# A change to a kernel

A Trainium2 kernel in Tile for eight cores. Each change is traced through the code before it is run; then its result is given, and at the end why.

## The inputs

From the reference program:

~~~python
kernel_name = 'mk_seq_postln_d1_jaxref_r4_e660eb'
~~~

The reference program's inputs, by name, type and shape, before any split over the cores:

~~~text
L0_attn_x: bfloat16 [4, 1024, 256]
L0_attn_norm_scale: bfloat16 [256]
L0_attn_w_in: bfloat16 [256, 1024]
L0_attn_conv_w: bfloat16 [4, 1, 512]
L0_attn_conv_b: bfloat16 [512]
L0_attn_A_log: bfloat16 [512, 16]
L0_attn_D: bfloat16 [512]
L0_attn_w_xproj: bfloat16 [512, 48]
L0_attn_w_dt: bfloat16 [16, 512]
L0_attn_b_dt: bfloat16 [512]
L0_attn_w_out: bfloat16 [512, 256]
L0_ffn_norm_weight: bfloat16 [256]
L0_ffn_router_w: bfloat16 [8, 256]
L0_ffn_sw1: bfloat16 [256, 1024]
L0_ffn_sb1: bfloat16 [1024]
L0_ffn_sw2: bfloat16 [1024, 256]
L0_ffn_sb2: bfloat16 [256]
L0_ffn_ew1: bfloat16 [8, 256, 1024]
L0_ffn_eb1: bfloat16 [8, 1024]
L0_ffn_ew2: bfloat16 [8, 1024, 256]
L0_ffn_eb2: bfloat16 [8, 256]
~~~

## The kernel

This version passes the check below.

~~~python
import contextlib
import concourse.tile as tile
import concourse.bass as bass
from concourse import mybir
from concourse.kernels.custom_comms.mesh import (
    tile_mesh_allgather_device,
    tile_mesh_alltoall_device,
)
BF = mybir.dt.bfloat16
F32 = mybir.dt.float32
FR = mybir.dt.float32r
A = mybir.AluOpType
F = mybir.ActivationFunctionType
AX = mybir.AxisListType
GROUPS = [list(range(8))]
T = 256
NCH = 4
NB = T // 128
EARLY = [8, 0, 1, 2]
LATE = [3, 4, 5, 6, 7]
EORDER = [8, 0, 1, 2, 3, 4, 5, 6, 7]
def input_shard_spec():
    return {
        "L0_attn_A_log": ("core_a", None),
        "L0_attn_D": ("core_a",),
        "L0_attn_b_dt": ("core_a",),
        "L0_attn_w_dt": (None, "core_a"),
    }
def kernel(tc, ins, outs):
    nc = tc.nc
    V, S, G, PE = nc.vector, nc.scalar, nc.gpsimd, nc.tensor
    P = lambda n: ins["L0_attn_" + n].ap()
    Q = lambda n: ins["L0_ffn_" + n].ap()
    out = outs[0]
    pid = nc.sync.partition_id()
    b = nc.sync.snap(pid % 4)
    h = nc.sync.snap(pid // 4)
    hoff = nc.sync.snap(h * 256)
    ooff = nc.sync.snap(256 - h * 256)
    with contextlib.ExitStack() as st:
        pool = lambda name, bufs, **k: st.enter_context(tc.tile_pool(name=name, bufs=bufs, **k))
        cst = pool("cst", 1)
        dram = pool("dram", 2, space=bass.MemoryType.DRAM)
        ps = pool("ps", 1, space=bass.MemoryType.PSUM)
        sb = pool("sb", 2)
        frcm = tc.tile_pool(name="frp", bufs=1)
        frp = frcm.__enter__()
        st.enter_context(tc.manual_schedule(engines={getattr(mybir.EngineType, e) for e in ("Activation", "SP", "PE", "DVE", "Pool")}))
        W = lambda shape: ps.tile(shape, F32, name="w", tag="w", bufs=4)
        dma = nc.sync.dma_start
        col = lambda ap: ap.rearrange("(k p) -> p k", p=128)
        x_sb = frp.tile([128, 8, 256], BF, name="x_sb")
        xv = P("x")[bass.ds(b, 1), :, :].rearrange("o (n p) d -> p (o n) d", p=128)
        dma(out=x_sb[:, 0:2, :], in_=xv[:, 0:2, :])
        w_in = P("w_in").rearrange("(k p) c -> p k c", p=128)
        win_sb = frp.tile([128, 2, 768], BF, name="win_sb")
        dma(out=win_sb[:, :, 0:256], in_=w_in[:, :, bass.ds(hoff, 256)])
        cw = P("conv_w").rearrange("k o c -> o k c")
        cwb = frp.tile([128, 4, 512], BF, name="cwb")
        dma(out=cwb[:, :, 0:256], in_=cw[:, :, bass.ds(hoff, 256)].broadcast_to([128, 4, 256]))
        ns_bf = frp.tile([128, 2], BF, name="ns_bf")
        dma(out=ns_bf[:], in_=col(P("norm_scale")))
        alog_bf = frp.tile([128, 2, 16], BF, name="alog_bf")
        dma(out=alog_bf[:], in_=P("A_log").rearrange("(k p) n -> p k n", p=128))
        dma(out=win_sb[:, :, 256:512], in_=w_in[:, :, bass.ds(ooff, 256)])
        dma(out=cwb[:, :, 256:512], in_=cw[:, :, bass.ds(ooff, 256)].broadcast_to([128, 4, 256]))
        cb_bf = frp.tile([128, 4], BF, name="cb_bf")
        dma(out=cb_bf[:, 0:2], in_=col(P("conv_b")[bass.ds(hoff, 256)]))
        dma(out=cb_bf[:, 2:4], in_=col(P("conv_b")[bass.ds(ooff, 256)]))
        wx_bf = frp.tile([128, 4, 48], BF, name="wx_bf")
        wxp = P("w_xproj")
        dma(out=wx_bf[:, 0:2, :], in_=wxp[bass.ds(hoff, 256), :].rearrange("(k p) n -> p k n", p=128))
        dma(out=wx_bf[:, 2:4, :], in_=wxp[bass.ds(ooff, 256), :].rearrange("(k p) n -> p k n", p=128))
        dma(out=x_sb[:, 2:8, :], in_=xv[:, 2:8, :])
        wdt_bf = frp.tile([16, 256], BF, name="wdt_bf")
        dma(out=wdt_bf[:], in_=P("w_dt"))
        bdt_bf = frp.tile([128, 2], BF, name="bdt_bf")
        dma(out=bdt_bf[:], in_=col(P("b_dt")))
        d_bf = frp.tile([128, 2], BF, name="d_bf")
        dma(out=d_bf[:], in_=col(P("D")))
        dma(out=win_sb[:, :, 512:768], in_=w_in[:, :, bass.ds(nc.sync.snap(hoff + 512), 256)])
        identf = cst.tile([128, 128], F32, name="identf")
        G.memset(identf[:], 1.0)
        neghalf = cst.tile([128, 8], F32, name="neghalf")
        G.memset(neghalf[:], -0.5)
        G.affine_select(out=identf[:], in_=identf[:], compare_op=A.is_equal, fill=0.0, base=0, pattern=[[-1, 128]], channel_multiplier=1)
        ident = cst.tile([128, 128], FR, name="ident")
        V.tensor_copy(ident[:], identf[:])
        iota8 = cst.tile([128, 8], F32, name="iota8")
        G.iota(iota8[:], pattern=[[1, 8]], base=0, channel_multiplier=0, allow_small_or_imprecise_dtypes=True)
        zero = cst.tile([128, 8], F32, name="zero")
        G.memset(zero[:], 0.0)
        def f32of(src, shape, name, eng=G, dt=F32):
            t = cst.tile(shape, dt, name=name)
            eng.tensor_copy(t[:], src[:])
            return t
        hnT = frp.tile([128, 2, 3 + 1024], FR, name="hnT")
        for k in range(2):
            G.tensor_copy(hnT[:, k, 0:3], zero[:, 0:3])
        ss = cst.tile([128, 8], F32, name="ss")
        rr = cst.tile([128, 8], F32, name="rr")
        ns = cst.tile([128, 2], F32, name="ns")
        def square(i):
            junk = frp.tile([128, 256], BF, name="junk", bufs=1)
            S.activation(junk[:], x_sb[:, i, :], F.Square, accum_out=ss[:, i : i + 1])
        def rsq(j0, j1):
            G.tensor_scalar(ss[:, j0:j1], ss[:, j0:j1], 1.0 / 256, 1e-5, A.mult, A.add)
            G.tensor_tensor(rr[:, j0:j1], ss[:, j0:j1], neghalf[:, 0 : j1 - j0], A.pow)
        hns = {}
        def mkhn(i, eng):
            hns[i] = frp.tile([128, 256], FR, name="hn", bufs=2)
            eng.tensor_scalar(hns[i][:], x_sb[:, i, :], rr[:, i : i + 1], 1.0, A.mult, A.mult)
        pts = {}
        def hnmm(i):
            if i % 2 == 0:
                pts[i // 2] = W([128, 2, 256])
            pt = pts[i // 2]
            for k in range(2):
                PE.matmul(pt[:, k, 128 * (i % 2) : 128 * (i % 2) + 128], hns[i][:, 128 * k : 128 * k + 128], ident[:], start=True, stop=True)
        def hnev(i0, act):
            for k in range(2):
                o = hnT[:, k, 3 + 128 * i0 : 3 + 128 * i0 + 256]
                if act:
                    S.activation(o, pts[i0 // 2][:, k, :], F.Copy, scale=ns[:, k : k + 1])
                else:
                    V.tensor_scalar(o, pts[i0 // 2][:, k, :], ns[:, k : k + 1], None, A.mult)
        wk = frp.tile([128, 2, 4, 512], FR, name="wk")
        def build_wk(g, k, eng):
            sl = slice(128 * g, 128 * g + 128)
            eng.tensor_tensor(wk[:, k, :, sl], win_sb[:, k, None, sl].broadcast_to([128, 4, 128]), cwb[:, :, sl], A.mult)
        square(0)
        square(1)
        rsq(0, 2)
        an = cst.tile([128, 2, 16], F32, name="an")
        S.activation(an[:], alog_bf[:], F.Exp)
        build_wk(0, 1, G)
        mkhn(0, V)
        mkhn(1, V)
        hnmm(0)
        hnmm(1)
        build_wk(0, 0, V)
        V.tensor_copy(ns[:], ns_bf[:])
        hnev(0, True)
        V.tensor_scalar(an[:], an[:], -1.0, None, A.mult)
        build_wk(1, 0, V)
        build_wk(1, 1, V)
        build_wk(2, 1, G)
        build_wk(2, 0, V)
        cb = f32of(cb_bf, [128, 4], "cb", V)
        build_wk(3, 0, V)
        build_wk(3, 1, G)
        wx = f32of(wx_bf, [128, 4, 48], "wx", V, dt=FR)
        wdt = f32of(wdt_bf, [16, 256], "wdt", V, dt=FR)
        bdt = f32of(bdt_bf, [128, 2], "bdt", V)
        df = f32of(d_bf, [128, 2], "df")
        diagD = cst.tile([128, 2, 128], FR, name="diagD")
        for k in range(2):
            G.tensor_scalar(diagD[:, k, :], identf[:], df[:, k : k + 1], 1.0, A.mult, A.mult)
        wres = frp.tile([128, 2, 256], FR, name="wres")
        carry = [[cst.tile([128, 16], F32, name=f"carry{p}{g}") for g in range(2)] for p in range(2)]
        L = {"w": {}}
        def load_expert(e, pl):
            pl = pl["late"] if isinstance(pl, dict) else pl
            t1 = pl.tile([128, 2, 1024], BF, name=f"w1_{e}", bufs=1)
            s1 = Q("sw1") if e == 8 else Q("ew1")[e]
            dma(out=t1[:], in_=s1.rearrange("(k p) n -> p k n", p=128))
            t2 = pl.tile([128, 8, 256], BF, name=f"w2_{e}", bufs=1)
            s2 = Q("sw2") if e == 8 else Q("ew2")[e]
            dma(out=t2[:], in_=s2.rearrange("(k p) n -> p k n", p=128))
            L["w"][e] = (t1, t2)
        ch = {j: {} for j in range(NCH)}
        def conv(j, half):
            c = ch[j]
            t0 = j * T
            if half == 0:
                x = c["xs"] = sb.tile([128, 2, T], FR, name="xs", bufs=3)
            else:
                x = c["xo"] = frp.tile([128, 2, T], FR, name="xo", bufs=1)
            pc = c["pc", half] = W([128, 2, T])
            for g in range(2):
                i = 0
                gg = 2 * half + g
                for k in range(2):
                    for tap in range(4):
                        PE.matmul(pc[:, g, :], wk[:, k, tap, 128 * gg : 128 * gg + 128], hnT[:, k, t0 + tap : t0 + tap + T], start=i == 0, stop=i == 7)
                        i += 1
        def silu(j, half, g):
            c = ch[j]
            S.activation(c["xo" if half else "xs"][:, g, :], c["pc", half][:, g, :], F.Silu, bias=cb[:, 2 * half + g : 2 * half + g + 1])
        def convres(j):
            c = ch[j]
            t0 = j * T
            res = sb.tile([128, 2, T], F32, name="res", bufs=3)
            pc = W([128, 2, T])
            for g in range(2):
                for k in range(2):
                    PE.matmul(pc[:, g, :], wres[:, k, 128 * g : 128 * g + 128], hnT[:, k, t0 + 3 : t0 + 3 + T], start=k == 0, stop=k == 1)
            S.activation(res[:], pc[:], F.Silu)
            c["res"] = res
        def proj(j):
            c = ch[j]
            xg = lambda g: (c["xs"] if g < 2 else c["xo"])[:, g % 2, :]
            pp = W([48, T])
            for g in range(4):
                PE.matmul(pp[:], wx[:, g, :], xg(g), start=g == 0, stop=g == 3)
            pr = sb.tile([48, T], FR, name="pr", bufs=2)
            S.activation(pr[:], pp[:], F.Copy)
            pb = W([128, NB, 16])
            for tb in range(NB):
                for g in range(4):
                    PE.matmul(pb[:, tb, :], xg(g)[:, 128 * tb : 128 * tb + 128], wx[:, g, 16:32], start=g == 0, stop=g == 3)
            bT = sb.tile([128, NB, 16], F32, name="bT", bufs=3)
            S.activation(bT[:], pb[:], F.Copy)
            cd = dram.tile([16, T], F32, name="cd", bufs=4)
            dma(out=cd[:], in_=pr[32:48, :].bitcast(F32))
            c["pr"], c["bT"], c["cd"] = pr, bT, cd
        def delta(j):
            c = ch[j]
            pd = W([128, 2, T])
            for g in range(2):
                PE.matmul(pd[:, g, :], wdt[:, 128 * g : 128 * g + 128], c["pr"][0:16, :], start=True, stop=True)
            dl = sb.tile([128, 2, T], F32, name="dl", bufs=3)
            for g in range(2):
                S.activation(dl[:, g, :], pd[:, g, :], F.Softplus, bias=bdt[:, g : g + 1])
            c["dl"] = dl
        def umul(j):
            c = ch[j]
            u = c["u"] = sb.tile([128, 2, T], FR, name="u", bufs=1)
            V.tensor_tensor(u[:], c["dl"][:], c["xs"][:].bitcast(F32), A.mult)
        def utrans(j):
            c = ch[j]
            pu = c["pu"] = W([128, NB, 2, 128])
            for tb in range(NB):
                for g in range(2):
                    PE.matmul(pu[:, tb, g, :], c["u"][:, g, 128 * tb : 128 * tb + 128], ident[:], start=True, stop=True)
        def uevac(j, act):
            c = ch[j]
            uT = c["uT"] = sb.tile([128, NB, 2, 128], FR, name="uT", bufs=2)
            if act:
                S.activation(uT[:], c["pu"][:], F.Copy)
            else:
                V.tensor_copy(uT[:], c["pu"][:])
        def mkdiag(j, n0, eng=G):
            c = ch[j]
            r = []
            for tb in range(NB):
                dg = sb.tile([128, 4, 128], FR, name="dg", bufs=4)
                eng.tensor_tensor(dg[:], identf[:, None, :].broadcast_to([128, 4, 128]), c["bT"][:, tb, n0 : n0 + 4, None].broadcast_to([128, 4, 128]), A.mult)
                r.append(dg)
            c["dg", n0] = r
        def bcast(j, n0):
            t = sb.tile([128, 4, T], F32, name="cbc", bufs=3)
            dma(out=t[:], in_=ch[j]["cd"][n0 : n0 + 4, :][None].broadcast_to([128, 4, T]))
            ch[j]["cb", n0] = t
        NQ = 8 * NCH
        qd = lambda s: (s // 8, 4 * ((s % 8) // 2), s % 2)
        def q_exp(s, half):
            j, n0, g = qd(s)
            c = ch[j]
            for n in range(n0 + 2 * half, n0 + 2 * half + 2):
                a = sb.tile([128, T], F32, name="a", bufs=16)
                S.activation(a[:], c["dl"][:, g, :], F.Exp, scale=an[:, g, n : n + 1])
                c["a", g, n] = a
        def ub_half(q):
            j, n0, g = qd(q // 2)
            c = ch[j]
            m = q % 2
            ub = ps.tile([128, 2, T], F32, name="ub", tag="ub", bufs=3)
            for tb in range(NB):
                PE.matmul(ub[:, :, 128 * tb : 128 * tb + 128], c["uT"][:, tb, g, :], c["dg", n0][tb][:, 2 * m : 2 * m + 2, :], start=True, stop=True)
            c["ub", n0, g, m] = ub
        def q_scan(s, half):
            j, n0, g = qd(s)
            c = ch[j]
            if half == 0:
                c["ht"] = sb.tile([128, 4, T], F32, name="ht", bufs=2)
            ht = c["ht"]
            for n in range(2 * half, 2 * half + 2):
                init = 0.0 if j == 0 else carry[(j - 1) % 2][g][:, n0 + n : n0 + n + 1]
                V.tensor_tensor_scan(ht[:, n, :], c["a", g, n0 + n][:], c["ub", n0, g, half][:, n % 2, :], init, A.mult, A.add)
        def q_hc(s):
            j, n0, g = qd(s)
            c = ch[j]
            ht = c["ht"]
            if j < NCH - 1:
                V.tensor_copy(carry[j % 2][g][:, n0 : n0 + 4], ht[:, :, T - 1])
            hc = sb.tile([128, 4, T], FR, name="hc", bufs=3)
            G.tensor_tensor(hc[:], ht[:], c["cb", n0][:], A.mult)
            c["hc", n0, g] = hc
        def q_sum(s):
            j, n0, g = qd(s)
            c = ch[j]
            if n0 == 0:
                if g == 0:
                    c["y"] = ps.tile([128, 2, T], F32, name="y", tag="y", bufs=1)
                PE.matmul(c["y"][:, g, :], diagD[:, g, :], c["xs"][:, g, :], start=g == 0, stop=False, skip_group_check=True)
            hc = c["hc", n0, g]
            for n in range(4):
                PE.matmul(c["y"][:, g, :], ident[:], hc[:, n, :], start=False, stop=n0 + n == 15, skip_group_check=True)
        def gate(j):
            c = ch[j]
            osd = sb.tile([128, 8, 2, T // 8], FR, name="osend", bufs=1)
            V.tensor_tensor(
                osd[:].rearrange("p s g i -> p g s i"),
                c["y"][:].rearrange("p g (s i) -> p g s i", s=8),
                c["res"][:].rearrange("p g (s i) -> p g s i", s=8),
                A.mult,
            )
            c["recv"] = sb.tile([128, 2, 8, T // 8], FR, name="recv", bufs=1)
            tile_mesh_alltoall_device(tc, c["recv"][:], osd[:], "R p S g i -> S p g R i", replica_groups=GROUPS)
        def ln_stats(src):
            stt = sb.tile([128, 6], F32, name="bst")
            V.bn_stats(stt[:], src[:])
            mv = sb.tile([128, 2], F32, name="bmv")
            V.bn_aggr(mv[:], stt[:])
            return mv
        def inv_std(mv):
            ve = sb.tile([128, 1], F32, name="bve")
            G.tensor_scalar(ve[:], mv[:, 1:2], 1.0, 1e-5, A.mult, A.add)
            rs = sb.tile([128, 1], F32, name="brs")
            G.tensor_tensor(rs[:], ve[:], neghalf[:, 0:1], A.pow)
            return rs
        def f_wout(s):
            recv = ch[s["j"]]["recv"]
            po = s["po"] = W([128, 256])
            rv = recv[:].rearrange("p g (h b) i -> p h g (b i)", h=2)
            for hh in range(2):
                for g in range(2):
                    PE.matmul(po[:], rv[:, hh, g, :], wout[:, 2 * hh + g, :], start=hh + g == 0, stop=hh + g == 2)
        def f_ln(s):
            y1 = s["y1"] = sb.tile([128, 256], F32, name="y1", bufs=1)
            V.scalar_tensor_tensor(y1[:], x_own[:, s["j"], :], 2.0, s["po"][:], A.mult, A.add)
            mv = s["mv"] = ln_stats(y1)
            rs = s["rs"] = inv_std(mv)
            t1 = sb.tile([128, 1], F32, name="lt1")
            G.tensor_tensor(t1[:], mv[:, 1:2], rs[:], A.mult)
            t2 = sb.tile([128, 1], F32, name="lt2")
            G.tensor_tensor(t2[:], t1[:], rs[:], A.mult)
            t3 = sb.tile([128, 1], F32, name="lt3")
            G.tensor_scalar(t3[:], t2[:], 1.0, 1e-8, A.mult, A.add)
            t4 = sb.tile([128, 1], F32, name="lt4")
            G.tensor_tensor(t4[:], t3[:], neghalf[:, 0:1], A.pow)
            rs2 = s["rs2"] = sb.tile([128, 1], F32, name="lt5")
            G.tensor_tensor(rs2[:], t4[:], rs[:], A.mult)
        def f_nm(s):
            nm = s["nm"] = sb.tile([128, 256], FR, name="nm", bufs=1)
            V.tensor_scalar(nm[:], s["y1"][:], s["mv"][:, 0:1], s["rs2"][:], A.subtract, A.mult)
            x1 = s["x1"] = sb.tile([128, 256], F32, name="x1", bufs=1)
            V.tensor_scalar(x1[:], s["y1"][:], s["mv"][:, 0:1], s["rs"][:], A.subtract, A.mult)
        def f_tr(s):
            pt = s["pt"] = W([128, 2, 128])
            for k in range(2):
                PE.matmul(pt[:, k, :], s["nm"][:, 128 * k : 128 * k + 128], ident[:], start=True, stop=True)
        def f_nmr(s):
            s["nmr"] = sb.tile([128, 2, 128], FR, name="nmr", bufs=1)
            for k in range(2):
                S.activation(s["nmr"][:, k, :], s["pt"][:, k, :], F.Copy, scale=nw[:, k : k + 1])
        def f_nmb(s):
            s["nmb"] = sb.tile([128, 2, 128], BF, name="nmb", bufs=2)
            V.tensor_copy(s["nmb"][:], s["nmr"][:].bitcast(F32))
        def f_router(s):
            pl = s["pl"] = W([128, 8])
            for k in range(2):
                PE.matmul(pl[:], s["nmr"][:, k, :], rw[:, k, :], start=k == 0, stop=k == 1)
        def f_lg(s):
            lg = s["lg"] = sb.tile([128, 8], F32, name="lg")
            V.tensor_scalar(lg[:], s["pl"][:], -1.0, 85.0, A.mult, A.min)
        def f_ex(s):
            ex = s["ex"] = sb.tile([128, 8], F32, name="ex")
            S.activation(ex[:], s["lg"][:], F.Exp)
        def f_top(s):
            pr1 = sb.tile([128, 8], F32, name="pr1")
            V.tensor_scalar(pr1[:], s["ex"][:], 1.0, None, A.add)
            prb = sb.tile([128, 8], F32, name="prb")
            V.reciprocal(prb[:], pr1[:])
            m8 = sb.tile([128, 8], F32, name="m8")
            i8 = sb.tile([128, 8], mybir.dt.uint32, name="i8")
            V.max(m8[:], prb[:])
            V.max_index(i8[:], m8[:], prb[:])
            dn = sb.tile([128, 1], F32, name="dn")
            V.tensor_scalar(dn[:], m8[:, 0:1], m8[:, 1:2], 1e-6, A.add, A.add)
            i8f = sb.tile([128, 2], F32, name="i8f")
            V.tensor_copy(i8f[:], i8[:, 0:2])
            rd = sb.tile([128, 1], F32, name="rd")
            V.reciprocal(rd[:], dn[:])
            mk = sb.tile([128, 8], F32, name="mk")
            V.tensor_scalar(mk[:], iota8[:], i8f[:, 0:1], None, A.is_equal)
            mk2 = sb.tile([128, 8], F32, name="mk2")
            V.scalar_tensor_tensor(mk2[:], iota8[:], i8f[:, 1:2], mk[:], A.is_equal, A.add)
            wg = s["wg"] = sb.tile([128, 9], F32, name="wg")
            V.scalar_tensor_tensor(wg[:, 0:8], prb[:], rd[:], mk2[:], A.mult, A.mult)
            V.memset(wg[:, 8:9], 1.0)
            wgr = s["wgr"] = sb.tile([128, 10], FR, name="wgr")
            V.tensor_copy(wgr[:, 0:9], wg[:])
        def f_pw(s):
            s["pw"] = W([9, 128])
            PE.matmul(s["pw"][:], s["wgr"][:, 0:9], ident[:], start=True, stop=True)
        def f_wT(s):
            s["wT"] = sb.tile([9, 128], BF, name="wT")
            V.tensor_copy(s["wT"][:], s["pw"][:])
        def f_pb2(s):
            s["pb2"] = W([128, 256])
            PE.matmul(s["pb2"][:], s["wT"][:], b2_bf[:], start=True, stop=True)
        def f_acc(s):
            s["acc"] = sb.tile([128, 256], F32, name="acc", bufs=2)
            V.tensor_tensor(s["acc"][:], s["x1"][:], s["pb2"][:], A.add)
        def e1mm(s, e, half):
            w1 = L["w"][e][0]
            ph = s["ph", e, half] = W([128, 4, 128])
            for m in range(4 * half, 4 * half + 4):
                for k in range(2):
                    PE.matmul(ph[:, m % 4, :], w1[:, k, 128 * m : 128 * m + 128], s["nmb"][:, k, :], start=k == 0, stop=k == 1)
        def e1act(s, e, half, eng, ms):
            if ("hT", e) not in s:
                s["hT", e] = sb.tile([128, 8, 128], BF, name="hT", bufs=2)
            be = 0 if e == 8 else 1 + e
            for m in ms:
                p = s["ph", e, half][:, m, :]
                mm = 4 * half + m
                o = s["hT", e][:, mm, :]
                if eng is S:
                    S.activation(o, p, F.Relu, bias=b1[:, mm, be : be + 1])
                else:
                    V.tensor_scalar(o, p, b1[:, mm, be : be + 1], 0.0, A.add, A.max)
        def e2mm(s, e):
            w2 = L["w"][e][1]
            po = s["po", e] = W([128, 256])
            for m in range(8):
                PE.matmul(po[:], s["hT", e][:, m, :], w2[:, m, :], start=m == 0, stop=m == 7)
        def e2add(s, e):
            V.scalar_tensor_tensor(s["acc"][:], s["po", e][:], s["wg"][:, e : e + 1], s["acc"][:], A.mult, A.add)
        def f_st(s):
            s["mv2"] = ln_stats(s["acc"])
            s["rsf"] = inv_std(s["mv2"])
        def f_ob(s):
            ob = sb.tile([128, 256], BF, name="ob", bufs=1)
            V.tensor_scalar(ob[:], s["acc"][:], s["mv2"][:, 0:1], s["rsf"][:], A.subtract, A.mult)
            s["every"] = sb.tile([128, 8, 256], BF, name="every", bufs=1)
            tile_mesh_allgather_device(tc, s["every"][:], ob[:], "R P F -> S P R F", replica_groups=GROUPS)
        def f_out(s):
            i = T // 8
            j = s["j"]
            for bb in range(4):
                dma(out=out[bb, T * j : T * j + T, :].rearrange("(r i) d -> i r d", r=8), in_=s["every"][i * bb : i * bb + i, :, :])
        def late_loads():
            nonlocal x_own, b2_bf
            wout_bf = frp.tile([128, 4, 256], BF, name="wout_bf")
            dma(out=wout_bf[:], in_=P("w_out").rearrange("(k p) d -> p k d", p=128))
            x_own = cst.tile([128, NCH, 256], BF, name="x_own")
            for bb in range(4):
                dma(
                    out=x_own[32 * bb : 32 * bb + 32, :, :],
                    in_=P("x")[bb].rearrange("(j r i) d -> r i j d", j=NCH, r=8)[bass.ds(pid, 1)].rearrange("o i j d -> (o i) j d"),
                )
            nw_bf = frp.tile([128, 2], BF, name="nw_bf")
            dma(out=nw_bf[:], in_=col(Q("norm_weight")))
            rwr_bf = frp.tile([8, 256], BF, name="rwr_bf")
            dma(out=rwr_bf[:], in_=Q("router_w"))
            b1r_bf = frp.tile([9, 1024], BF, name="b1r_bf")
            dma(out=b1r_bf[0:1, :], in_=Q("sb1")[None, :])
            dma(out=b1r_bf[1:9, :], in_=Q("eb1"))
            b2_bf = cst.tile([9, 256], BF, name="b2_bf")
            dma(out=b2_bf[0:8, :], in_=Q("eb2"))
            dma(out=b2_bf[8:9, :], in_=Q("sb2")[None, :])
            wout_parts.append((wout_bf, nw_bf, rwr_bf, b1r_bf))
        wout_parts = []
        def late_prep():
            nonlocal wout, nw, rw, b1
            wout_bf, nw_bf, rwr_bf, b1r_bf = wout_parts[0]
            wout = f32of(wout_bf, [128, 4, 256], "wout", dt=FR)
            nw = f32of(nw_bf, [128, 2], "nw")
            identb = frp.tile([16, 16], BF, name="identb")
            G.tensor_copy(identb[:], identf[0:16, 0:16])
            pr = W([128, 2, 8])
            for k in range(2):
                PE.matmul(pr[:, k, :], rwr_bf[:, 128 * k : 128 * k + 128], identb[0:8, 0:8], start=True, stop=True)
            rw = cst.tile([128, 2, 8], FR, name="rw")
            V.tensor_copy(rw[:], pr[:])
            pb = W([128, 8, 9])
            for m in range(8):
                PE.matmul(pb[:, m, :], b1r_bf[:, 128 * m : 128 * m + 128], identb[0:9, 0:9], start=True, stop=True)
            b1 = cst.tile([128, 8, 9], F32, name="b1")
            V.tensor_copy(b1[:], pb[:])
        x_own = wout = nw = rw = b1 = b2_bf = None
        conv(0, 0)
        silu(0, 0, 0)
        square(2)
        square(3)
        silu(0, 0, 1)
        square(4)
        square(5)
        conv(0, 1)
        silu(0, 1, 0)
        square(6)
        square(7)
        silu(0, 1, 1)
        rsq(2, 8)
        for k in range(2):
            G.tensor_copy(wres[:, k, :], win_sb[:, k, 512:768])
        for e in EARLY[0:2]:
            load_expert(e, cst)
        mkhn(2, G)
        mkhn(3, G)
        proj(0)
        hnmm(2)
        hnmm(3)
        mkdiag(0, 0, V)
        delta(0)
        bcast(0, 0)
        bcast(0, 4)
        q_exp(0, 0)
        q_exp(0, 1)
        umul(0)
        utrans(0)
        uevac(0, False)
        for q in range(3):
            if q == 2:
                hnev(2, False)
            ub_half(q)
        mkhn(4, G)
        mkhn(5, G)
        mkdiag(0, 4, G)
        for s in (1, 2):
            q_exp(s, 0)
            q_exp(s, 1)
        at = {}
        def put(s, point, fn, *a):
            at.setdefault((s, point), []).append((fn, a))
        def run(s, point):
            for fn, a in at.pop((s, point), []):
                fn(*a)
        put(0, "A", late_loads)
        for e in EARLY[2:]:
            put(0, "A", load_expert, e, cst)
        put(0, "A", hnmm, 4)
        put(0, "A", hnmm, 5)
        put(0, "B", hnev, 4, False)
        put(0, "E", mkhn, 6, G)
        put(0, "E", mkhn, 7, G)
        put(1, "A", hnmm, 6)
        put(1, "A", hnmm, 7)
        put(1, "B", hnev, 6, False)
        put(9, "A", late_prep)
        noexp = set()
        for j, b0 in ((1, 2), (2, 7), (3, 11)):
            put(b0, "A", conv, j, 0)
            put(b0, "B", silu, j, 0, 0)
            put(b0, "B", silu, j, 0, 1)
            put(b0, "B", conv, j, 1)
            put(b0 + 1, "A0", silu, j, 1, 0)
            put(b0 + 1, "A0", silu, j, 1, 1)
            noexp.add(b0 + 1)
            if j == 1:
                put(b0 + 1, "A0", convres, 0)
            put(b0 + 1, "A0", convres, j)
            put(b0 + 1, "A0", proj, j)
            put(b0 + 1, "B", delta, j)
            put(8 * j - 3, "A", umul, j)
            put(8 * j - 3, "B", utrans, j)
            put(8 * j - 2, "A", uevac, j, True)
        def free_frp():
            frcm.__exit__(None, None, None)
            L["late"] = st.enter_context(tc.tile_pool(name="late", bufs=1, reuse_waits="tile"))
        put(13, "A", free_frp)
        for i, e in enumerate(LATE):
            put(13 + i, "A", load_expert, e, L)
        def sched_ffn(j, t, start, tail=False):
            s = {"j": j}
            put(t, "E", f_wout, s)
            put(t + 1, "A", f_ln, s)
            put(t + 2, "A", f_nm, s)
            put(t + 2, "A", f_tr, s)
            put(t + 2, "B", f_nmr, s)
            put(t + 3, "A", f_nmb, s)
            put(t + 3, "A", f_router, s)
            put(t + 3, "B", f_lg, s)
            put(t + 4, "A", f_ex, s)
            put(t + 4, "B", f_top, s)
            put(t + 4, "E", f_pw, s)
            put(t + 5, "A", f_wT, s)
            put(t + 5, "A", f_pb2, s)
            put(t + 5, "B", f_acc, s)
            q = start
            for i, e in enumerate(EORDER):
                nd = (3,) if q < NQ else (2, 3)
                na = tuple(m for m in range(4) if m not in nd)
                for half in range(2):
                    pt = "AB"[half]
                    put(q, pt, e1mm, s, e, half)
                    put(q, pt, e1act, s, e, half, S, na)
                    put(q, "B" if half == 0 else "E", e1act, s, e, half, V, nd)
                put(q + 1, "B", e2mm, s, e)
                put(q + 2, "A", e2add, s, e)
                q += 1
            put(q + 1, "A", f_st, s)
            put(q + 1, "B", f_ob, s)
            put(q + 4, "B", f_out, s)
            return q
        q = 0
        for j in range(NCH):
            put(8 * j + 9, "A", gate, j)
            q = sched_ffn(j, 8 * j + 10, max(q, 8 * j + 14))
        s = 0
        while s < NQ or at:
            run(s, "A0")
            if 0 <= s - 2 < NQ:
                q_sum(s - 2)
            if s < NQ:
                q_scan(s, 0)
                if s + 3 < NQ and s not in noexp:
                    q_exp(s + 3, 0)
                if 2 * s + 3 < 2 * NQ:
                    ub_half(2 * s + 3)
            run(s, "A")
            if s < NQ:
                j2, n2, g2 = qd(min(s + 2, NQ - 1))
                if s + 2 < NQ and g2 == 0 and s >= 2:
                    bcast(j2, n2)
                    mkdiag(j2, n2)
                q_scan(s, 1)
                if s + 3 < NQ and s not in noexp:
                    q_exp(s + 3, 1)
                if 2 * s + 4 < 2 * NQ:
                    ub_half(2 * s + 4)
            run(s, "B")
            if s < NQ:
                if s in noexp and s + 3 < NQ:
                    q_exp(s + 3, 0)
                    q_exp(s + 3, 1)
                q_hc(s)
            run(s, "E")
            s += 1
~~~

## The check

Each version is built for the chip and then run in the instruction-level simulator with its race detector on. The run must end, and the outputs must be finite and agree with the reference within bounds. A version can fail by a data race, a semaphore race, a deadlock, NaN or inf, wrong values, a read of memory that it has not written, or a refusal by the build. The simulator fills memory that was never written with NaN and refuses most reads of bytes that still belong to an earlier tile. Tile gives a tile its slot at its first write; tiles of one tag take their slots in the order in which the code first writes them, while other ready work may be reordered; a deadlock over slots is found when the kernel is built.

## Change 1, to the kernel above

~~~diff
--- before.py
+++ after.py
@@ -273,7 +273,7 @@
             j, n0, g = qd(s)
             c = ch[j]
             if half == 0:
-                c["ht"] = sb.tile([128, 4, T], F32, name="ht", bufs=2)
+                c["ht"] = sb.tile([128, 4, T], F32, name="ht", bufs=3)
             ht = c["ht"]
             for n in range(2 * half, 2 * half + 2):
                 init = 0.0 if j == 0 else carry[(j - 1) % 2][g][:, n0 + n : n0 + n + 1]
@@ -316,10 +316,8 @@
             return mv
         def inv_std(mv):
             ve = sb.tile([128, 1], F32, name="bve")
-            G.tensor_scalar(ve[:], mv[:, 1:2], 1.0, 1e-5, A.mult, A.add)
-            rs = sb.tile([128, 1], F32, name="brs")
-            G.tensor_tensor(rs[:], ve[:], neghalf[:, 0:1], A.pow)
-            return rs
+            G.tensor_scalar(ve[:], mv[:, 1:2], 1e-5, -0.5, A.add, A.pow)
+            return ve
         def f_wout(s):
             recv = ch[s["j"]]["recv"]
             po = s["po"] = W([128, 256])
@@ -332,21 +330,17 @@
             V.scalar_tensor_tensor(y1[:], x_own[:, s["j"], :], 2.0, s["po"][:], A.mult, A.add)
             mv = s["mv"] = ln_stats(y1)
             rs = s["rs"] = inv_std(mv)
+        def f_x1(s):
+            mv, rs = s["mv"], s["rs"]
             t1 = sb.tile([128, 1], F32, name="lt1")
-            G.tensor_tensor(t1[:], mv[:, 1:2], rs[:], A.mult)
-            t2 = sb.tile([128, 1], F32, name="lt2")
-            G.tensor_tensor(t2[:], t1[:], rs[:], A.mult)
-            t3 = sb.tile([128, 1], F32, name="lt3")
-            G.tensor_scalar(t3[:], t2[:], 1.0, 1e-8, A.mult, A.add)
-            t4 = sb.tile([128, 1], F32, name="lt4")
-            G.tensor_tensor(t4[:], t3[:], neghalf[:, 0:1], A.pow)
+            V.scalar_tensor_tensor(t1[:], mv[:, 1:2], rs[:], rs[:], A.mult, A.mult)
             rs2 = s["rs2"] = sb.tile([128, 1], F32, name="lt5")
-            G.tensor_tensor(rs2[:], t4[:], rs[:], A.mult)
+            G.tensor_scalar(rs2[:], t1[:], 1e-8, -0.5, A.add, A.pow)
+            x1 = s["x1"] = sb.tile([128, 256], F32, name="x1", bufs=1)
+            V.tensor_scalar(x1[:], s["y1"][:], mv[:, 0:1], rs[:], A.subtract, A.mult)
         def f_nm(s):
             nm = s["nm"] = sb.tile([128, 256], FR, name="nm", bufs=1)
-            V.tensor_scalar(nm[:], s["y1"][:], s["mv"][:, 0:1], s["rs2"][:], A.subtract, A.mult)
-            x1 = s["x1"] = sb.tile([128, 256], F32, name="x1", bufs=1)
-            V.tensor_scalar(x1[:], s["y1"][:], s["mv"][:, 0:1], s["rs"][:], A.subtract, A.mult)
+            V.tensor_scalar(nm[:], s["x1"][:], s["rs2"][:], None, A.mult)
         def f_tr(s):
             pt = s["pt"] = W([128, 2, 128])
             for k in range(2):
@@ -568,28 +562,28 @@
             s = {"j": j}
             put(t, "E", f_wout, s)
             put(t + 1, "A", f_ln, s)
+            put(t + 1, "E0", f_x1, s)
             put(t + 2, "A", f_nm, s)
-            put(t + 2, "A", f_tr, s)
+            put(t + 2, "A2", f_tr, s)
             put(t + 2, "B", f_nmr, s)
             put(t + 3, "A", f_nmb, s)
-            put(t + 3, "A", f_router, s)
+            put(t + 3, "A2", f_router, s)
             put(t + 3, "B", f_lg, s)
             put(t + 4, "A", f_ex, s)
             put(t + 4, "B", f_top, s)
-            put(t + 4, "E", f_pw, s)
+            put(t + 5, "A0", f_pw, s)
             put(t + 5, "A", f_wT, s)
-            put(t + 5, "A", f_pb2, s)
+            put(t + 5, "A2", f_pb2, s)
             put(t + 5, "B", f_acc, s)
             q = start
             for i, e in enumerate(EORDER):
-                nd = (3,) if q < NQ else (2, 3)
-                na = tuple(m for m in range(4) if m not in nd)
+                nd = ((2, 3), ()) if q < NQ else ((2, 3), (2, 3))
                 for half in range(2):
-                    pt = "AB"[half]
-                    put(q, pt, e1mm, s, e, half)
-                    put(q, pt, e1act, s, e, half, S, na)
-                    put(q, "B" if half == 0 else "E", e1act, s, e, half, V, nd)
-                put(q + 1, "B", e2mm, s, e)
+                    na = tuple(m for m in range(4) if m not in nd[half])
+                    put(q, ("A0", "A")[half], e1mm, s, e, half)
+                    put(q, "AB"[half], e1act, s, e, half, S, na)
+                    put(q, "B" if half == 0 else "E", e1act, s, e, half, V, nd[half])
+                put(q + 1, "A2", e2mm, s, e)
                 put(q + 2, "A", e2add, s, e)
                 q += 1
             put(q + 1, "A", f_st, s)
@@ -612,6 +606,7 @@
                 if 2 * s + 3 < 2 * NQ:
                     ub_half(2 * s + 3)
             run(s, "A")
+            run(s, "A2")
             if s < NQ:
                 j2, n2, g2 = qd(min(s + 2, NQ - 1))
                 if s + 2 < NQ and g2 == 0 and s >= 2:
@@ -627,6 +622,8 @@
                 if s in noexp and s + 3 < NQ:
                     q_exp(s + 3, 0)
                     q_exp(s + 3, 1)
+            run(s, "E0")
+            if s < NQ:
                 q_hc(s)
             run(s, "E")
             s += 1
~~~

### Trace

1. The diff, in order.
 - `ht`: tag `ht` in `sb` goes from 2 to 3 slots.
 - `inv_std`: one Pool `tensor_scalar` (add, pow) on tag `bve`. Tag `brs` disappears.
 - `f_ln` is cut after `inv_std`. New `f_x1` writes `lt1` on DVE, `lt5` on Pool and `x1` on DVE. Tags `lt2` to `lt4` disappear.
 - `f_nm` reads `x1` and `rs2`.
 - `sched_ffn`: new points `E0` and `A2`. `f_tr`, `f_router`, `f_pb2` and `e2mm` move to `A2`, and `f_pw` to `t + 5` `A0`. `e1mm` half 0 goes to `A0` and half 1 to `A`. `nd` becomes a pair by half.
 - The main loop runs `A2` after `A`, and `E0` before `q_hc`.

2. Space. `ht` adds 4·256·4 = 4096 bytes per partition. The removed tags give back about 256.
 - `cst`: experts 32768, `wout` 4096, `x_own` 2048, the rest about 5408, so about 44320.
 - `sb`: `xs`+`res`+`dl` 18432, `pr` 2048, `bT` 384, `u` 2048, `uT` 4096, `dg` 8192, `cbc` 12288, `a` 16384, `ht` 12288, `hc` 12288, `osend`+`recv` 4096, and FFN tiles about 17664. Sum 110208.
 - `frp`: `wk` 16384, `hnT` 8224, `x_sb` and `cwb` 4096 each, `win_sb` 3072, others about 12416. Sum 48288, more than the 40960 of `late`.
 - Total 202816, against about 208 KiB (the Trainium skill, SBUF). About 10 KB remain for the printed tiles. Any SBUF inside the mesh helpers is left out.

3. Are the new arithmetic operands legal and equal in value? `G.tensor_scalar(ve[:], mv[:, 1:2], 1e-5, -0.5, A.add, A.pow)` gives (var+1e-5)^-0.5, as the two old instructions did. Both operands are in SBUF, and Pool already runs `A.pow` in `tensor_tensor`. For its `tensor_scalar` form the Trainium skill does not say. `lt1` = var·rs·rs, and `lt5` = (lt1+1e-8)^-0.5, without the former final `rs` factor. `f_nm` multiplies `x1` = (y1-mean)·rs by it, so the missing factor is inside `x1`. The value of `nm` agrees up to rounding.

4. Who writes each name before its read? `s["mv"]` and `s["rs"]` come from `f_ln` at t+1 `A`, and `f_x1` runs at t+1 `E0`. `f_nm` at t+2 reads `x1` and `rs2`, both written by then. `f_acc` at t+5 reads `x1`, whose next write is at t+9, so one slot suffices. `bve` has two slots and each value dies in the iteration that made it: in `f_x1` or in `f_ob`.

5. Do all points drain? `run(s, "A2")` and `run(s, "E0")` stand outside the `s < NQ` tests, so tail entries at s ≥ 32 run. The `A0` run heads the loop.

6. Experts start at 14, 23, 32 and 41. For j=0, `nmb` is written at 13 `A` and the first `e1mm` is at 14 `A0`. `wg` is written at 14 `B`, and `f_pw` at 15 `A0` reads `wgr`. `acc` is written at 15 `B`, before `e2add` at 16 `A`. Expert 3 computes at 18 `A0` and is loaded at 13 `A`. Expert 7 computes at 22 and is loaded at 17. For j=1, `nmb` takes its second slot at 21 while j=0 reads to 22. For j=2 at 29 the first slot has been free since 22. For j=3 at 37 the second has been free since 31.

7. Is all of `hT` written? For q < 32, half 0 uses ACT for m 0,1 and DVE for 2,3; half 1 uses `na` = (0,1,2,3) on ACT and DVE nothing. For q ≥ 32 both halves split two and two, with DVE's second part at `E`. `e2mm` follows at q+1 `A2`. The next expert's `hT` is first written at q+1 `A` and needs the slot of the expert before, read at q `A2`. Two slots close it.

8. PSUM: `w` 4 banks, `ub` 3, `y` 1, all eight. Count live `w` tiles in code order. At 15: `A0` pw, ph0; `A` frees pw and adds ph1; `A2` adds pb2 and po, four live; `B` frees pb2, ph0, ph1. At 16: `A0` po, ph0; `A` runs `e2add` first, as it was registered first, then ph1; `A2` adds the next po, three. At 19: old expert po, wout's po, ph0; `e2add` frees one before ph1. At 20: ph0, ph1, expert po, pt, four. Each allocation so far has a slot freed earlier in the code.

9. Iteration 21 is tighter. `A2` leaves ph0, ph1, expert po and `pl` live. At `B`, `put(8 * j - 3, "B", utrans, j)` for j=3 was registered before the FFN entries, so `pu` is a fifth tile, ahead of the `e1act` and `f_lg` that free slots. Does PE wait for something that waits for PE? ph0 is freed by DVE's `e1act` for m 2,3. Before it, DVE has `q_scan(21, 1)`, whose `ub` number 43 PE made in iteration 20. ph1 is freed by ACT's `e1act`; before it ACT has `q_exp(24, 1)`, whose `a` slots come from scans of s=20, already ahead. `pl` is freed by DVE's `f_lg`. None of these needs `utrans(3)` or any later PE instruction. PE stalls, the other queues move on, and a slot frees: a delay and no cycle. It holds whether the oldest slot or any free slot is taken.

10. Iteration 22: `pu`, expert po and ph0 at `A0` make three. `A` runs `uevac(3)` first, then `e2add`, then ph1. Iteration 13 has only `pl` beside `pu`. Iteration 23: po, pw, ph0; `A` frees po and pw; ph1; then expert po and pb2 at `A2`, four. Iteration 31 counts po, ph0, pw, then four at `A2`. From 32 on, ph1 lives to `E`, yet `f_wout(3)` at 34 `E` is registered after j=2's `e1act`. The tail closes.

11. `ub` keeps its order: `ub_half(2*s+3)` follows `q_scan(s, 0)`, three live at most. The third `ht` slot only loosens reuse. `q_hc` still follows both scans, and its carry copy precedes the next chunk's read by several iterations.

12. Bank sharing between ACT and DVE on one ph bank (m 0,1 against 2,3) collides if unordered (the Trainium skill, PSUM). Tile serializes same-bank accesses of two engines within a tensor, and the split is of the same kind as before.

13. Weighing: no missing write, slot cycle or overflow follows from the printed lines. The riskiest access is `utrans(3)`'s first write to a fifth `w` tile in iteration 21. It is closed by `put(q, "B" if half == 0 else "E", e1act, s, e, half, V, nd[half])`, which DVE can reach without PE. Remaining doubt is Pool's `tensor_scalar` with pow and how the build treats that forward wait. The forecast is a pass.

Verdict before the run: it passes the check (chance of passing: 77 in 100).

### Result

The version was refused by the build.

~~~text
AssertionError: tensor_scalar on nc.gpsimd: op0=add and op1=pow must each be one of bypass, add, subtract, mult, max, min, is_equal, is_gt, is_ge, is_le, is_lt, the Pool engine's TENSOR_SCALAR op set (neuron-cc: NCC_IXCG966 "Instruction engine check failed (Pool)"; a bit-vector op pair is a Vector-engine-only form there, NCC_IBIR766). not_equal and the bit-vector ops run on nc.vector.tensor_scalar; divide, pow, mod and abs_max on neither engine's tensor_scalar
~~~

## Trying a fix

The build refuses a Pool `tensor_scalar` with op0=add and op1=pow: pow is outside the op set that the message lists for Pool, and the message rules it out on the Vector engine's `tensor_scalar` too. Change 1 brought in that pair twice: in `inv_std`, from `mv[:, 1:2]` to `ve` with 1e-5 and -0.5, and in `f_x1`, from `t1` to `rs2` with 1e-8 and -0.5. The kernel before it raised to -0.5 by Pool `tensor_tensor` against `neghalf`, which passed. A repair that keeps the power in Pool `tensor_tensor` has to supply the sum and the power as two instructions at both places. Moving either line to DVE would meet the same refusal. Writing the power in place keeps the removed tags `brs` and `lt2` to `lt4` away, and keeps the shortened chain and the new points.

~~~diff
--- before.py
+++ after.py
@@ -317,5 +317,6 @@
         def inv_std(mv):
             ve = sb.tile([128, 1], F32, name="bve")
-            G.tensor_scalar(ve[:], mv[:, 1:2], 1e-5, -0.5, A.add, A.pow)
+            G.tensor_scalar(ve[:], mv[:, 1:2], 1.0, 1e-5, A.mult, A.add)
+            G.tensor_tensor(ve[:], ve[:], neghalf[:, 0:1], A.pow)
             return ve
         def f_wout(s):
@@ -336,5 +337,6 @@
             V.scalar_tensor_tensor(t1[:], mv[:, 1:2], rs[:], rs[:], A.mult, A.mult)
             rs2 = s["rs2"] = sb.tile([128, 1], F32, name="lt5")
-            G.tensor_scalar(rs2[:], t1[:], 1e-8, -0.5, A.add, A.pow)
+            G.tensor_scalar(rs2[:], t1[:], 1.0, 1e-8, A.mult, A.add)
+            G.tensor_tensor(rs2[:], rs2[:], neghalf[:, 0:1], A.pow)
             x1 = s["x1"] = sb.tile([128, 256], F32, name="x1", bufs=1)
             V.tensor_scalar(x1[:], s["y1"][:], mv[:, 0:1], rs[:], A.subtract, A.mult)
~~~

Both pairs become mult and add, which the message allows, followed by the `tensor_tensor` pow that the kernel already used. The in-place operands match element for element, Tile orders the two Pool instructions, and no tile is added. What the refusal may have hidden is the slot wait of `utrans(3)`, a fifth `w` tile in iteration 21. Its release needs only DVE and ACT work that does not wait for PE, so a pass is likelier than a deadlock. Chance of passing: 79 in 100.

The patched version passed the check.

The pass confirms that the Pool pair of mult and add, followed by `tensor_tensor` with `A.pow`, builds at both places and gives values within bounds; it was not run on a chip. The patch cures the fault for the check, with no order beyond what the data need. It gives up the single-instruction form in `inv_std` and `f_x1`. The two hunks were run together, so neither is proven alone.

## Why change 1 failed

Each engine's `tensor_scalar` has its own operator set, and both operators of the pair have to be in it. The rule comes from the build's message. Before the change the power went through another instruction, `G.tensor_tensor(rs[:], ve[:], neghalf[:, 0:1], A.pow)`, with the exponent as a tensor, and Pool's `tensor_scalar` held only mult and add.

On a chip. The build refuses this version, so no program exists and nothing reaches a chip.

The trace in hindsight. Step 3 went wrong. It quoted the right line, wrote "Pool already runs `A.pow` in `tensor_tensor`", left the `tensor_scalar` form open and moved on to values. Step 13 kept the point only as remaining doubt. Legality in one instruction was let stand for legality in another. The code printed a strong hint: `rsq`, `inv_std` and `f_ln` each spend a Pool `tensor_scalar` on mult and add, then a separate `tensor_tensor` with the memset tile `neghalf` for the power. No `tensor_scalar` in the passing kernel uses `pow`. That suggests the rule without proving it.

The refusal says nothing for or against the slot reasoning of steps 8 to 11. The patched version leaves those lines unchanged and passed, so the fifth `w` tile that step 9 found in iteration 21 caused no deadlock. The pass supports that conclusion, but it does not test each count.

To carry over. When a change folds two instructions into one `tensor_scalar`, check both operators against that instruction's own set on the engine that runs it; `pow` accepted by Pool's `tensor_tensor` does not make it legal in `tensor_scalar`, on Pool or on DVE.
